# A change to a kernel

A Trainium2 kernel in raw Bass. Each change is traced through the code before it is run; then its result is given, and at the end why.

## The inputs

The reference program's inputs, by name, type and shape:

~~~text
x: float32 [32, 128, 128]
ctx_1024: float32 [32, 128, 128]
mask_1x1xSxS2_ik0: int32 [1, 1, 128, 128]
L0_attn_Wq: float32 [128, 128]
L0_attn_bq: float32 [128]
L0_attn_Wk: float32 [32, 128]
L0_attn_bk: float32 [32]
L0_attn_Wv: float32 [32, 128]
L0_attn_bv: float32 [32]
L0_attn_Wo: float32 [128, 128]
L0_attn_bo: float32 [128]
L0_xattn_w_q: float32 [128, 128]
L0_xattn_b_q: float32 [128]
L0_xattn_w_k: float32 [128, 128]
L0_xattn_b_k: float32 [128]
L0_xattn_w_v: float32 [128, 128]
L0_xattn_b_v: float32 [128]
L0_xattn_w_o: float32 [128, 128]
L0_xattn_b_o: float32 [128]
L0_ffn_sg_w: float32 [256, 128]
L0_ffn_su_w: float32 [256, 128]
L0_ffn_sd_w: float32 [128, 256]
L0_ffn_router_w: float32 [8, 128]
L0_ffn_routing_bias: float32 [8]
L0_ffn_wg: float32 [8, 256, 128]
L0_ffn_wu: float32 [8, 256, 128]
L0_ffn_wd: float32 [8, 128, 256]
L1_attn_Wq: float32 [1024, 128]
L1_attn_Wk: float32 [1024, 128]
L1_attn_Wv: float32 [1024, 128]
L1_attn_Wo: float32 [128, 1024]
L1_attn_rel_bias: float32 [32, 16]
L1_xattn_Wq: float32 [128, 128]
L1_xattn_bq: float32 [128]
L1_xattn_Wk: float32 [128, 128]
L1_xattn_bk: float32 [128]
L1_xattn_Wv: float32 [128, 128]
L1_xattn_bv: float32 [128]
L1_xattn_Wo: float32 [128, 128]
L1_xattn_bo: float32 [128]
L1_ffn_router_w: float32 [128, 8]
L1_ffn_w1: float32 [8, 128, 128]
L1_ffn_w2: float32 [8, 128, 128]
L1_ffn_shared_gate_up: float32 [128, 256]
L1_ffn_shared_down: float32 [128, 128]
L1_ffn_shared_gate_w: float32 [128, 1]
~~~

## The kernel

This version passes the check below. Parts that the changes do not touch are left out, as marked.

~~~python
from contextlib import ExitStack
from dataclasses import dataclass
from typing import Callable
import numpy as np
import concourse.bass as bass
from concourse import mybir
ALU = mybir.AluOpType
ACT = mybir.ActivationFunctionType
AX = mybir.AxisListType
F32 = mybir.dt.float32
F32R = mybir.dt.float32r
BF16 = mybir.dt.bfloat16
I32 = mybir.dt.int32
B, S, D = 32, 128, 128
H, HD = 16, 8
G = 2
# ... lines 17 to 51 left out
def need(engine, semaphore, value):
    if isinstance(value, int) and value <= 0:
        return
    engine.wait_ge(semaphore, value)
# ... lines 56 to 58 left out
class Semaphores:
# ... lines 60 to 75 left out
    def clear(self):
        with self.nc.Block() as block:
            @block.gpsimd
            def _(pool):
# ... lines 80 to 82 left out
class Stage:
    def __init__(self, semaphores, name):
        self.semaphores, self.name = semaphores, name
    def __call__(self, label):
        self.semaphores.made.append(self.semaphores.nc.alloc_semaphore(f"{self.name}_{label}"))
        return self.semaphores.made[-1]
    def keep(self, label):
        self.semaphores.kept.append(self.semaphores.nc.alloc_semaphore(f"{self.name}_{label}"))
        return self.semaphores.kept[-1]
# ... lines 92 to 128 left out
class Prepare:
# ... lines 130 to 142 left out
    def sources(self, found):
        return [(staging[:, cut], source[:, cut]) for staging, source, *_ in found for cut in self.cuts(source.shape[1])]
    def n_early(self):
        return sum(len(self.cuts(source.shape[1])) for _, source, *_ in self.splits[:self.LATE])
    def load(self, engine, step, of_steps, pieces, loaded):
        each = -(-len(pieces) // of_steps)
        for staging, source in pieces[step * each:(step + 1) * each]:
            engine.dma_start(staging, source).then_inc(loaded, 16)
    def spread_bias(self, engine, by_rel_stored):
        source, by_rel_dram, _ = self.by_rel
        copies = KVH * S // D
        engine.dma_start(by_rel_dram.ap().rearrange("h (p i) r -> (h p) i r", i=copies), source[:].unsqueeze(1).to_broadcast([D, copies, RELS])).then_inc(by_rel_stored, 16)
    def load_bias(self, sp, by_rel_stored, bias_loaded):
        _, by_rel_dram, bias = self.by_rel
        sp.wait_ge(by_rel_stored, 16)
        for h in range(KVH):
            sp.dma_start(bias[:, h % 2, h // 2, :], bass.AP(by_rel_dram, h * S * RELS + S - 1, [[RELS - 1, S], [1, S]])).then_inc(bias_loaded, 16)
        sp.wait_ge(bias_loaded, 16 * KVH)
    def take_hi(self, nc, act, i, early_loaded, late_loaded, hi_made):
# ... lines 162 to 165 left out
        whole, hi, _ = self.split_pieces()[i]
# ... lines 167 to 171 left out
    def fold(self, nc, pool, i, folds_loaded, fold_step):
        staging, _, halves, total, factor = self.folds[i]
# ... lines 174 to 182 left out
class Norm:
# ... lines 184 to 201 left out
    def finish(self, nc, pool, slot, batch, n, var_ready, count, finished, step=None, moments=None, var_eps=None):
        ring, these, plain = slice(slot, slot + n), bass.ds(batch, n), slice(0, n)
# ... lines 204 to 211 left out
    def normalise(self, nc, out, x_sb, batch):
        one = bass.ds(batch, 1)
# ... lines 214 to 216 left out
def row(x_sb, batch):
    return x_sb[:, bass.ds(batch, 1), :].rearrange("s a d -> s (a d)")
# ... lines 219 to 287 left out
def head_attention(nc, sem, name, x_sb, norm, ident, identb, QK, layers, mask, scale, prepare, opening, make_lead, staging, make_follow, handed):
    with ExitStack() as ctx:
        tiles = ExitStack()
        def sb(label, shape, dt=F32):
            return tiles.enter_context(nc.sbuf_tensor(f"{name}_{label}", shape, dt))
        def psum(label, shape, dt=F32):
            return tiles.enter_context(nc.psum_tensor(f"{name}_{label}", shape, dt))
# ... lines 295 to 301 left out
        NL = len(layers)
        NB_ALL, NG_ALL = NL * B, NL * NG
        kv_src = [source for _, source in layers]
# ... lines 305 to 307 left out
        xn = sb("xn", [S, G, D])
# ... lines 309 to 326 left out
        if masked:
            mask_in = sb("mask_in", [S, 2, S], I32)
            keep = sb("keep", [S, 2, S])
# ... lines 330 to 336 left out
        loaded, qk_loaded = [sem(f"loaded{i}") for i in range(NL)], [sem(f"qk_loaded{i}") for i in range(NL)]
# ... lines 338 to 352 left out
        qk_stored = [sem.keep(f"qk_stored{p}") for p in range(2)]
# ... lines 354 to 387 left out
        def normed(engine, group):
            engine.wait_ge(rstd_ready, norm.SLOTS // G + NG_ALL - NG + (group + 1) * MG // G)
# ... lines 390 to 413 left out
        def load_vo_weights(engine, i):
            w = layers[i][0]
            for dst, src in ((wv, w["v"]), (wo, w["o"]), (bv, w["bv"]), (bo, w["bo"])):
                engine.dma_start(dst[i][:], src).then_inc(loaded[i], 16)
        def sp_program(sp):
# ... lines 419 to 429 left out
            if masked:
                sp.dma_start(mask_in[:, 0, :], mask[0]).then_inc(loaded[0], 16)
                sp.dma_start(mask_in[:, 1, :], mask[1]).then_inc(loaded[0], 16)
# ... lines 433 to 435 left out
            def emit(t):
# ... lines 437 to 444 left out
                if t.has(-2 * LA, 2 * NG_ALL - 1 - 2 * LA):
# ... lines 446 to 454 left out
                    for lo, hi in WINDOWS:
                        n = (hi - lo) * HD
                        source = bass.AP(qk_dram[p], half * HH * GT, [[H * GT, n], [(PARTS + lo) * D * GT, 2], [1, HH * GT]])
# ... lines 458 to 460 left out
                if kv_src[to] is not None and t.k % 2 == 0 and t.has(-2 * FA, 2 * NG_ALL - 4 - 2 * FA):
# ... lines 462 to 466 left out
                    sp.dma_start(kvT[p][:], kv_src[to][:, bass.ds(t.group(GT, (FA + 1 - to * NG) * GT), GT)]).then_inc(kv_loaded[p], 16)
                if t.reg is None and prepare.splits and t.k in LATE_LOAD:
                    if t.k == LATE_LOAD[0]:
                        sp.wait_ge(prep_lo, Prepare.PIECES)
                    prepare.load(sp, LATE_LOAD.index(t.k), len(LATE_LOAD), prepare.late(), prep_late)
# ... lines 472 to 479 left out
        def pool_program(pool):
# ... lines 481 to 521 left out
            def emit(t):
# ... lines 523 to 525 left out
                if not even and t.has(1 - 2 * FA, 2 * NG_ALL - 1 - 2 * FA):
                    split(t)
                    of = layer_of(t, FA)
                    if t.k == 2 * (of * NG - FA) + 1:
                        pool.wait_ge(loaded[of], 16 * LOADS)
                    pool.wait_ge(xn_ready, t.group(1, FA + 1))
                    xg = x_sb[:, bass.ds(t.group(G, (FA - of * NG) * G), G), :]
# ... lines 533 to 553 left out
        def dve_program(dve):
# ... lines 555 to 559 left out
            def read_masks():
                nc.vector.memset(ones[:], 1.0).then_inc(mask_step, 1)
                dve.wait_ge(loaded[0], 16 * LOADS)
                nc.vector.tensor_scalar(keep[:], mask_in[:], 0.0, None, ALU.not_equal).then_inc(mask_step, 1)
                dve.wait_ge(mask_step, 2)
                nc.vector.tensor_reduce(row_any[:], keep[:, 0, :], AX.X, ALU.max).then_inc(mask_step, 1)
            def make_drops():
# ... lines 567 to 569 left out
                nc.vector.tensor_scalar(keep[:], keep[:], -1.0, 1e30, ALU.add, ALU.mult).then_inc(mask_step, 1)
                dve.wait_ge(mask_step, 6)
                nc.vector.tensor_scalar(drop_q[:], keep[:, 0, :], row_any[:, 0:1], None, ALU.mult).then_inc(mask_step, 1)
                nc.vector.tensor_tensor(drop_k[:], keep[:, 1, :], any_all[:], ALU.mult).then_inc(mask_step, 1)
                dve.wait_ge(mask_step, 8)
            def normalise(t):
# ... lines 576 to 583 left out
                for j in range(G):
                    last = norm.normalise(nc, xn[:, j, :], x_sb, t.group(G, (FA + 1 - layer_of(t, FA + 1) * NG) * G + j))
# ... lines 586 to 652 left out
        def act_program(act):
# ... lines 654 to 662 left out
            def emit(t):
# ... lines 664 to 702 left out
                if prev:
                    of = layer_at(t, -1)
                    if t.k == of * B + 1:
                        act.wait_ge(loaded[of], 16 * LOADS)
# ... lines 707 to 733 left out
        def pe_program(pe):
            if opening is not None:
                pe.wait_ge(opening.ident_step, 3)
            def count_masks():
                pe.wait_ge(mask_step, 3)
                nc.tensor.matmul(ps_xv[:, 0, 0:S], ones[:], keep[:, 1, :], start=True, stop=True).then_inc(mask_step, 1)
# ... lines 740 to 796 left out
            def transpose_x(t):
                pe.wait_ge(xn_ready, t.group(1, FA + 1))
                need(pe, v_ready, t.group(1, VA))
                for j in range(G):
                    last = nc.tensor.transpose(ps_xv[:, 0, j * S:(j + 1) * S], xn[:, j, :], ident[:])
# ... lines 802 to 814 left out
            def project_v(t):
                p, of = slot(t, VA), layer_of(t, VA)
                if t.k == 2 * (of * NG - VA):
                    pe.wait_ge(loaded[of], 16 * LOADS)
# ... lines 819 to 907 left out
def shared_heads(nc, sem, name, x_sb, norm, ident, folded, bias, ctx, bank_scores, bank_pT_v, bank_o, bank_xy, bank_k, bank_q):
    def sb(label, shape, dt=F32, side="left"):
        return ctx.enter_context(nc.sbuf_tensor(f"{name}_{label}", shape, dt, side=side))
    wq, wk, wv, wo = folded
    xn = sb("xn", [S, G, D], side="right")
# ... lines 913 to 951 left out
    def normalise(t):
        need(dve, xT_made, t.group(1, FG + 1))
        for j in range(G):
            last = norm.normalise(nc, xn[:, j, :], x_sb, t.group(G, (FG + 1) * G + j))
# ... lines 956 to 1023 left out
    def pe_step(t):
# ... lines 1025 to 1043 left out
        if front:
            pe.wait_ge(xn_ready, t.group(1, FG + 1))
            need(pe, x_done, t.batch(1, 0))
            for b in range(G):
                last = nc.tensor.transpose(ps_xy[:, b * S:(b + 1) * S], xn[:, b, :], ident[:])
# ... lines 1049 to 1085 left out
    def pe_early(front, part):
        if part == 0:
            pe.wait_ge(xn_ready, front + 1)
            need(pe, qk_ready, 2 * front)
            for b in range(G):
                last = nc.tensor.transpose(ps_k[:, 0, b * S:(b + 1) * S], xn[:, b, :], ident[:])
# ... lines 1092 to 1101 left out
MG = 4
NMG = B // MG
MT = MG * S
EXP = 8
SLOTS = 16
CHUNKS = (
    [(None, True)] * 2 + [(e, True) for e in range(EXP) for _ in range(2)],
# ... lines 1109 to 1142 left out
def experts(nc, sem, name, x_sb, norm, ident, QK, w, small, matrices, layer, out, ctx, normed, over):
# ... lines 1144 to 1147 left out
    n_up = sum(up for _, up in chunks)
# ... lines 1149 to 1152 left out
    def sb(label, shape, dt=F32, stack=ctx):
        return stack.enter_context(nc.sbuf_tensor(f"{name}_{label}", shape, dt))
# ... lines 1155 to 1162 left out
    cT_dram = nc.dram_tensor(f"{name}_cT_dram", (NMG, SLOTS, MG, S), F32).ap()
    share = [sb(f"share{p}", [128, rows, MG, S]) for p in range(2)]
    share_loaded = [sem(f"share_loaded{p}") for p in range(2)]
    def load_share(sp, p, group):
        sp.dma_start(share[p][:].rearrange("f e b t -> f (e b t)").unsqueeze(1),
                     cT_dram[bass.ds(group, 1), 0:rows, :, :].rearrange("g e b t -> g (e b t)").partition_broadcast(128)
# ... lines 1169 to 1171 left out
    xn = [spare[0][:, p].rearrange("s (a d) -> s a d", a=MG) for p in range(2)]
    xnT = [spare[1][:, p] for p in range(2)]
    combine = spare[2][:, 0].rearrange("s (g e b) -> s g e b", e=SLOTS, b=MG)
# ... lines 1175 to 1182 left out
    def psum(label, shape):
        return ctx.enter_context(nc.psum_tensor(f"{name}_{label}", shape, F32))
# ... lines 1185 to 1190 left out
    ps_tok = psum("ps_tok", [S, MG, D])
# ... lines 1192 to 1217 left out
    SECOND = {"logits": (0, 2), "squash": (0, 4), "find0": (0, 6), "mark0": (0, 8), "find1": (0, 9), "mark1": (0, 11), "write": (0, 12),
              "turn": (0, 14), "keep": (0, 15)} if sigmoid_top2 else {
              "logits": (0, 2), "squash": (0, 4), "find0": (0, 7), "mark0": (1, 0), "find1": (1, 2), "mark1": (1, 4), "write": (1, 5),
              "turn": (1, 7), "keep": (1, 8)}
    def second(t, c, stage):
        return t.reg is None and (t.k, c) == SECOND[stage]
    def half_of(h, n):
        return slice(h * n // 2, (h + 1) * n // 2)
# ... lines 1226 to 1233 left out
    def as_group(tile):
        return tile.rearrange("f (b t) -> f b t", b=MG)
# ... lines 1236 to 1238 left out
    def sp_rest(sp):
        def store_combine(h):
            sp.wait_ge(cT_ready, h + 1)
            sp.dma_start(cT_dram.rearrange("(q a) e b t -> (a e b) q t", a=2)[:, half_of(h, 4), :], combineT[:, half_of(h, 4), :]).then_inc(cT_stored, 16)
            sp.wait_ge(cT_stored, 16 * (h + 1))
        store_combine(0)
        for these, semaphore in ((slice(0, HEAD_ROWS), share_head), (slice(HEAD_ROWS, rows), share_loaded[0])):
            sp.dma_start(share[0][:, these].rearrange("f e b t -> f (e b t)").unsqueeze(1),
                         cT_dram[0:1, these, :, :].rearrange("g e b t -> g (e b t)").partition_broadcast(128)).then_inc(semaphore, 16)
        def emit(t):
# ... lines 1249 to 1258 left out
            if is_last and t.has(1, NMG):
                sp.wait_ge(x_added, t.batch(1, 1))
                apart(sp, t, turns_sp)
                these = bass.ds(t.batch(MG, -MG), MG)
# ... lines 1263 to 1266 left out
    def pool_front(pool, t):
        if t.k == -1:
            pool.sem_inc(xl_ready, 1)
        if t.has(0, NMG - 1):
            pool.wait_ge(xh_ready, t.batch(1, 2))
            tokens = bass.ds(t.batch(MT), MT)
            nc.gpsimd.tensor_tensor(xl[:, tokens], xnT[t.k % 2], xh[:, tokens].bitcast(F32), ALU.subtract).then_inc(xl_ready, 1)
    def pool_rest(pool):
        pool_front(pool, Turn(None, NMG - 1))
        over(pool)
        def emit(t):
            for c, (row, up) in enumerate(chunks):
                if not is_last and c in NORM_C and t.has(2, NMG + 1):
                    step = NORM_C.index(c)
# ... lines 1281 to 1283 left out
                    norm.finish(nc, pool, t.k % 2 * MG, t.batch(MG, -2 * MG), MG, var_ready, t.batch(1, -1), rstd_ready, step)
# ... lines 1285 to 1304 left out
    def dve_front(dve, t):
        if t.has(-1, NMG - 2):
            normed(dve, t.k + 1)
            need(dve, xT_made, t.batch(1, 0))
            for j in range(MG):
                last = norm.normalise(nc, xn[(t.k + 1) % 2][:, j, :], x_sb, t.batch(MG, MG + j))
# ... lines 1311 to 1319 left out
    def route_logits(dve, h):
        these = half_of(h, B)
# ... lines 1322 to 1328 left out
    def route_weigh(dve, h):
        these, gate = half_of(h, B), combine[:, half_of(h, NMG), EXP, :]
# ... lines 1331 to 1337 left out
    def route_find(dve, h, choice):
        these = half_of(h, B)
        source, top = (probs, others)[choice][:, these], best[:, choice, these]
# ... lines 1341 to 1343 left out
    def route_mark(dve, h, choice):
        these = half_of(h, B)
        mark = chosen[:, choice, these]
        did(nc.vector.tensor_reduce(place[:, these], hit[:, these], AX.X, ALU.max))
        did(nc.vector.tensor_tensor(mark, hit[:, these], per_token(place[:, these]), ALU.is_equal))
        if choice == 0:
            did(nc.vector.tensor_tensor(others[:, these], probs[:, these], mark, ALU.subtract))
            did(nc.vector.tensor_tensor(others[:, these], others[:, these], mark, ALU.subtract))
    def route_write(dve, h):
        these, groups = half_of(h, B), half_of(h, NMG)
        by_expert = combine[:, groups, 0:EXP, :].rearrange("s g e b -> s g b e")
        weight = probs[:, these].rearrange("s (g b) e -> s g b e", b=MG)
        did(nc.vector.tensor_tensor(hit[:, these], chosen[:, 0, these], chosen[:, 1, these], ALU.add))
        if sigmoid_top2:
# ... lines 1358 to 1360 left out
            factor = total[:, these].rearrange("s (g b) -> s g b", b=MG).unsqueeze(3).to_broadcast([S, NMG // 2, MG, EXP])
        else:
            factor = hit[:, these].rearrange("s (g b) e -> s g b e", b=MG)
# ... lines 1364 to 1377 left out
    def dve_rest(dve):
# ... lines 1379 to 1427 left out
        def emit(t):
            now, prev = t.has(0, NMG - 1), t.has(1, NMG)
            for c in range(C):
# ... lines 1431 to 1436 left out
                if prev and c == ADD_C:
                    dve.wait_ge(y_turned, t.batch(1, 1))
                    nc.vector.tensor_tensor(x_sb[:, bass.ds(t.batch(MG, -MG), MG), :], ps_tok[:], x_sb[:, bass.ds(t.batch(MG, -MG), MG), :],
                                            ALU.add).then_inc(x_added, 1)
                if not is_last and prev and c == ADD_C + 1:
                    dve.wait_ge(x_added, t.batch(1, 1))
                    apart(dve, t, turns_dve)
                    for j in range(MG):
                        last = norm.take_stats(nc, x_sb, (t.k - 1) % 2 * MG + j, t.batch(MG, j - MG))
                    last.then_inc(stats_taken, 1)
                if not is_last and prev and c == ADD_C + 2:
# ... lines 1448 to 1451 left out
                    for j in range(MG):
                        last = norm.aggregate(nc, (t.k - 1) % 2 * MG + j)
# ... lines 1454 to 1456 left out
    def act_front(act, t):
# ... lines 1458 to 1460 left out
        if t.has(0, NMG - 1):
# ... lines 1462 to 1465 left out
            nc.scalar.copy(xh[:, bass.ds(t.batch(MT), MT)], ps_xT[:, t.k % 2, :]).then_inc(xh_ready, 1)
    def route_squash(act, h):
        these = half_of(h, B)
# ... lines 1469 to 1472 left out
        else:
            nc.scalar.activation(probs[:, these], others[:, these], ACT.Exp)
            nc.scalar.activation(combine[:, half_of(h, NMG), EXP, :], logits[:, these, EXP].rearrange("s (g b) -> s g b", b=MG), ACT.Exp,
                                 scale=-1.0).then_inc(squashed, 1)
    def keep_combine(act, h):
        act.wait_ge(cT_made, h + 1)
        nc.scalar.copy(combineT[:, half_of(h, 4), :], ps_cT[:, half_of(h, 4), :]).then_inc(cT_ready, 1)
    def act_route(act):
        route_squash(act, 0)
    def act_rest(act):
# ... lines 1483 to 1500 left out
        def emit(t):
            now, prev = t.has(0, NMG - 1), t.has(1, NMG)
            for c in range(C):
# ... lines 1504 to 1515 left out
                if second(t, c, "keep"):
                    keep_combine(act, 1)
        pair_steps(act, emit, FIRST, LOOP_FROM, LOOP_TO, LAST)
    def pe_front(pe, t):
# ... lines 1520 to 1522 left out
        if t.has(0, NMG - 1):
# ... lines 1524 to 1527 left out
            for j in range(MG):
                last = nc.tensor.transpose(ps_xT[:, t.k % 2, j * S:(j + 1) * S], xn[t.k % 2][:, j, :], ident[:])
            last.then_inc(xT_made, 1)
        if t.has(1, NMG):
# ... lines 1532 to 1534 left out
            for j in range(MG):
                last = nc.tensor.matmul(ps_logits[:, bass.ds(t.batch(MG, j - MG), 1), :].rearrange("s a e -> s (a e)"),
                                        xnT[(t.k - 1) % 2][:, j * S:(j + 1) * S], router[:], start=True, stop=True)
            last.then_inc(logits_made, 1)
    def pe_rest(pe):
# ... lines 1540 to 1545 left out
        def first_products(t, c, group):
            k = (t.k + group) * C + c
            tokens_hi, tokens_lo = (v[:, bass.ds(t.batch(MT, group * MT), MT)] for v in (xh, xl))
# ... lines 1549 to 1567 left out
        def emit(t):
            now, prev = t.has(0, NMG - 1), t.has(1, NMG)
            for c in range(C):
# ... lines 1571 to 1578 left out
                if prev and c == TURN_C:
                    pe.wait_ge(y_copied, t.batch(1, 1))
                    need(pe, x_added, t.batch(1, 0))
                    for j in range(MG):
# ... lines 1583 to 1586 left out
                if second(t, c, "turn"):
                    turn_combine(1)
        def turn_combine(h):
            pe.wait_ge(combined, h + 1)
            for q in (2 * h, 2 * h + 1):
                last = nc.tensor.transpose(ps_cT[:, q, :], combine[:, 2 * q:2 * q + 2].rearrange("s g e b -> s (g e b)"), ident[:])
            last.then_inc(cT_made, 1)
        pe.wait_ge(xl_ready, 2)
        for c in range(EARLY):
            first_products(Turn(None, FIRST), c, 1)
        pe.wait_ge(xh_ready, NMG - 1)
        turn_combine(0)
        for c in range(EARLY, LAG):
            first_products(Turn(None, FIRST), c, 1)
        pe_front(pe, Turn(None, NMG - 1))
        pair_steps(pe, emit, FIRST + 1, LOOP_FROM, LOOP_TO, LAST)
    return Follow(sp_start, None, None, sp_rest, None, pool_front, pool_rest, dve_front, dve_logits, dve_choose, dve_combine, dve_rest,
                  act_front, act_route, act_rest, pe_front, pe_rest)
W = S
HALF_B = B // 2
CLEARS = 13
PER_HALF = (HALF_B * S * 2 + EXP * (W - 1)) // W
COUNTS = 16
F = 256
def sparse_experts(nc, sem, name, x_sb, norm, ident, QK, w, small, matrices, ctx, normed, over, blank, ahead):
    def sb(label, shape, dt=F32, stack=ctx):
        return stack.enter_context(nc.sbuf_tensor(f"{name}_{label}", shape, dt))
    def psum(label, shape):
        return ctx.enter_context(nc.psum_tensor(f"{name}_{label}", shape, F32))
    router, router_bias, rank = small
    gate_up_hi, gate_up_lo, down = matrices
    xh, xl = sb("xh", [D, B * S], F32R), sb("xl", [D, B * S], F32R)
    xnT = [sb(f"xnT{p}", [D, MT]) for p in range(2)]
    logits = sb("logits", [S, B, EXP])
    probs = sb("probs", [S, B, EXP])
    hit = sb("hit", [S, B, EXP])
    others = sb("others", [S, B, EXP])
    chosen = sb("chosen", [S, 2, B, EXP])
    total, place, best = sb("total", [S, B]), sb("place", [S, B]), sb("best", [S, 2, B])
    many = sb("many", [S, 2, HALF_B + 1, EXP], BF16)
    tables = sb("tables", [S, COUNTS + EXP * EXP + PER_HALF + S])
    before, ones = sb("before", [S, S], BF16), sb("ones", [S, S], BF16)
    above = tables[:, 0:COUNTS]
    earlier = tables[:, COUNTS:COUNTS + EXP * EXP].rearrange("s (e i) -> s e i", e=EXP)
    starts = tables[:, COUNTS + EXP * EXP:COUNTS + EXP * EXP + PER_HALF]
    spare = [q[:, 0].rearrange("r h t -> r (h t)").bitcast(F32).rearrange("r (p c) -> r p c", p=2) for q in QK]
    xn = [spare[g // 2][:, g % 2].rearrange("s (a d) -> s a d", a=MG) for g in range(NMG)]
    more = sb("more", [S, EXP, COUNTS])
    tiles = sb("tiles", [S, EXP])
    base_of = sb("base_of", [S, EXP, EXP])
    base = sb("base", [S, EXP])
    where = sb("where", [S, HALF_B, EXP])
    slot = sb("slot", [S, 2, HALF_B])
    index = sb("index", [S, 2, B], I32)
    weight = sb("weight", [S, 2, B])
    ended = sb("ended", [S, PER_HALF, EXP])
    tile_of = sb("tile_of", [S, PER_HALF])
    expert_of = sb("expert_of", [S, 2, PER_HALF], I32)
    act_out = [sb(f"act_out{p}", [S, F]) for p in range(3)]
    hidden = [sb(f"hidden{p}", [S, F]) for p in range(3)]
    hT_hi = [sb(f"hT_hi{p}", [128, F], F32R) for p in range(3)]
    hT_lo = [sb(f"hT_lo{p}", [128, F], F32R) for p in range(3)]
    xs = [sb(f"xs{p}", [S, D]) for p in range(RING)]
    rh = [sb(f"rh{p}", [D, W], F32R) for p in range(3)]
    rl = [sb(f"rl{p}", [D, W], F32R) for p in range(3)]
    y_sb = [sb(f"y_sb{p}", [S, D]) for p in range(RING)]
    GATHERS = 8
    gathered = [sb(f"gathered{p}", [S, D]) for p in range(GATHERS)]
    stats, moments, var_eps = sb("stats", [S, B, 6]), sb("moments", [S, B, 2]), sb("var_eps", [S, B])
    xs_dram = [nc.dram_tensor(f"{name}_xs_dram{h}", (PER_HALF * W, D), F32).ap() for h in range(2)]
    y_dram = [nc.dram_tensor(f"{name}_y_dram{h}", (PER_HALF * W, D), F32).ap() for h in range(2)]
    ps_y0 = psum("ps_y0", [S, MT])
    ps_xT = psum("ps_xT", [D, 2, MT])
    ps_gu = psum("ps_gu", [S, 2, 2 * F])
    ps_hT = psum("ps_hT", [128, 2, MT])
    ps_y1 = psum("ps_y1", [S, MT])
    ps_y = [ps_y1, ps_y0]
    ps_logits = ps_y0[:].rearrange("s (b e) -> s b e", e=SLOTS)
    ps_where = [ps_xT[:, h, 0:(HALF_B + 1) * EXP].rearrange("s (b e) -> s b e", e=EXP) for h in range(2)]
    small_loaded, preset, blanked, cleared = sem("small_loaded"), sem("preset"), sem("blanked"), sem("cleared")
    xn_ready, xT_made, xnT_ready, xh_ready, xl_ready = sem("xn_ready"), sem("xT_made"), sem("xnT_ready"), sem("xh_ready"), sem("xl_ready")
    logits_made, route_step, squashed, marked = sem("logits_made"), sem("route_step"), sem("squashed"), sem("marked")
    counted, placed, mapped = sem("counted"), sem("placed"), sem("mapped")
    scattered = [sem.keep(f"scattered{h}") for h in range(2)]
    xs_loaded = [sem(f"xs_loaded{p}") for p in range(RING)]
    rT_made, rh_ready, rl_ready = sem("rT_made"), sem("rh_ready"), sem("rl_ready")
    first_done, act_ready, hidden_ready, hT_made = sem("first_done"), sem("act_ready"), sem("hidden_ready"), sem("hT_made")
    hi_ready, lo_ready, last_done, half_added, y_out = sem("hi_ready"), sem("lo_ready"), sem("last_done"), sem("half_added"), sem("y_out")
    y_stored = [sem(f"y_stored{p}") for p in range(RING)]
    loaded = [sem.keep(f"gathered{p}") for p in range(GATHERS)]
    mixed, stats_taken, moments_ready, var_ready, rstd_ready = sem("mixed"), sem("stats_taken"), sem("moments_ready"), sem("var_ready"), sem("rstd_ready")
    SHARED = 32
    ROUTED = 2 * PER_HALF
    UNITS_ALL = B + ROUTED
    TURN_IN, LAG, TURN_H = 5, 3, 1
    FIRST, LAST = -LAG, UNITS_ALL
    SECOND = {"logits": 0, "squash": 1, "find0": 3, "mark0": 4, "find1": 5, "mark1": 6, "count": 7, "place": 8, "map": 10}
    MIX_FROM, MIX_EACH = SHARED + PER_HALF + 6, 2
    LEAD_UNIT, LEAD_ALONE, LEAD_MIX = UNITS_ALL - 13, -3, -2
    LEAD_TURNS = {B - 6: 3, B - 4: 5, B - 2: 7}
    LEAD_FRONT, ONE_TURN = (LEAD_UNIT, LEAD_UNIT + 6), LEAD_UNIT
    def routed(u):
        return SHARED <= u < SHARED + ROUTED
    def batch_of(u):
        return u if u < SHARED else u - ROUTED
    def unit_of(b):
        return b if b < SHARED else b + ROUTED
    def exists(u):
        return 0 <= u < UNITS_ALL
    def half_of(u):
        return (u - SHARED) // PER_HALF
    def xT_of(u):
        n = u - SHARED
        return ps_xT[:, 0 if u >= ONE_TURN else n % 2, 0:W]
    def rows_of(dram, u):
        j = (u - SHARED) % PER_HALF
        return dram[half_of(u)][j * W:(j + 1) * W]
    def stored_of(u):
        return (u - SHARED) // RING + 1
    def half(h, n):
        return slice(h * n // 2, (h + 1) * n // 2)
    def sp_start(sp):
        for dst, src in ((router, w["router"]), (router_bias, w["router_bias"]), (rank, w["rank"])):
            sp.dma_start(dst[:], src).then_inc(small_loaded, 16)
    def sp_tables(sp):
        sp.wait_ge(xnT_ready, 2)
        sp.dma_start(tables[:], w["tables"]).then_inc(small_loaded, 16)
    def pool_blank(pool):
        nc.gpsimd.memset(blank, 0.0).then_inc(blanked, 1)
    def sp_clear(sp, i):
        if i == 0:
            sp.wait_ge(blanked, 1)
        n = 6 * B
        for dram in xs_dram:
            to = dram.rearrange("(p r) d -> p (r d)", p=S).rearrange("p (k n) -> p k n", n=n)
            sp.dma_start(to[:, 2 * i:2 * i + 2, :], blank.unsqueeze(1).to_broadcast([S, 2, n])).then_inc(cleared, 16)
    def sp_rest(sp):
        over(sp)
        for u in range(SHARED - 8, UNITS_ALL + 1):
            n = u + 8
            if exists(n) and routed(n):
                sp.wait_ge(scattered[half_of(n)], 16 * 2 * HALF_B)
                need(sp, rT_made, n - SHARED - RING + 1)
                sp.dma_start(xs[n % RING][:], rows_of(xs_dram, n)).then_inc(xs_loaded[n % RING], 16)
            n = u - 1
            if exists(n) and routed(n):
                sp.wait_ge(y_out, n + 1)
                sp.dma_start(rows_of(y_dram, n), y_sb[n % RING][:]).then_inc(y_stored[n % RING], 16)
    def pool_front(pool, t):
        if t.k == -1:
            pool.sem_inc(xl_ready, 1)
        if t.has(0, NMG - 1):
            pool.wait_ge(xh_ready, t.batch(1, 2))
            tokens = bass.ds(t.batch(MT), MT)
            nc.gpsimd.tensor_tensor(xl[:, tokens], xnT[t.k % 2][:], xh[:, tokens].bitcast(F32), ALU.subtract).then_inc(xl_ready, 1)
    def pool_rest(pool):
        def finish(i):
            pool.wait_ge(moments_ready, norm.SLOTS * (i + 1))
            norm.finish(nc, pool, norm.SLOTS * i, norm.SLOTS * i, norm.SLOTS, var_ready, i + 1, rstd_ready, None, moments, var_eps)
        over(pool)
        ahead.lead.pool(At(None, ahead.steps()[0]))
        pool.wait_ge(cleared, 32 * CLEARS)
        for h in range(2):
            pool.wait_ge(placed, h + 1)
            pool.wait_ge(xn_ready, NMG // 2 * (h + 1))
# ... lines 1752 to 1760 stand in the diff
                last = max(u for u in range(SHARED, SHARED + (h + 1) * PER_HALF) if u % RING == p)
                pool.wait_ge(y_stored[p], 16 * stored_of(last))
            for b in range(h * HALF_B, (h + 1) * HALF_B):
                if b == h * HALF_B + 9:
# ... lines 1765 to 1775 stand in the diff
                finish(1)
        for k in range(max(LEAD_TURNS.values()) + 1, ahead.steps().stop):
            ahead.lead.pool(At(None, k))
        finish(3)
        pool.wait_ge(rstd_ready, 4)
    def dve_front(dve, t):
        if t.has(-1, NMG - 2):
            normed(dve, t.k + 1)
            for j in range(MG):
                last = norm.normalise(nc, xn[t.k + 1][:, j, :], x_sb, t.batch(MG, MG + j))
            last.then_inc(xn_ready, 1)
    step = 0
    def did(ins):
        nonlocal step
        step += 1
        ins.then_inc(route_step, 1)
        nc.vector.wait_ge(route_step, step)
    def per_token(v):
        return v.unsqueeze(2).to_broadcast([S, HALF_B, EXP])
    def route_logits(dve, h):
        these = half(h, B)
        dve.wait_ge(logits_made, 1 + (h + 1) * NMG // 2)
        nc.vector.tensor_tensor(logits[:, these], ps_logits[:, these, 0:EXP], router_bias[:, 0:EXP].unsqueeze(1).to_broadcast([S, HALF_B, EXP]),
                                ALU.add).then_inc(squashed, 1)
    def route_find(dve, h, choice):
        these = half(h, B)
        source, top = (probs, others)[choice][:, these], best[:, choice, these]
        if choice == 0:
            dve.wait_ge(squashed, 2 * h + 2)
        did(nc.vector.tensor_reduce(top, source, AX.X, ALU.max))
        did(nc.vector.tensor_tensor(hit[:, these], source, per_token(top), ALU.is_equal))
        did(nc.vector.tensor_tensor(hit[:, these], hit[:, these], rank[:].unsqueeze(1).to_broadcast([S, HALF_B, EXP]), ALU.mult))
    def route_mark(dve, h, choice):
        these = half(h, B)
        mark = chosen[:, choice, these]
        did(nc.vector.tensor_reduce(place[:, these], hit[:, these], AX.X, ALU.max))
        did(nc.vector.tensor_tensor(mark, hit[:, these], per_token(place[:, these]), ALU.is_equal))
        if choice == 0:
            did(nc.vector.tensor_tensor(others[:, these], probs[:, these], mark, ALU.subtract))
            did(nc.vector.tensor_tensor(others[:, these], others[:, these], mark, ALU.subtract))
    def route_count(dve, h):
        these = half(h, B)
        nc.vector.tensor_tensor(many[:, h, 0:HALF_B, :], chosen[:, 0, these], chosen[:, 1, these], ALU.add).then_inc(marked, 1)
    def route_place(dve, h):
        these = half(h, B)
        dve.wait_ge(counted, h + 1)
        if h == 0:
            dve.wait_ge(cleared, 32 * CLEARS)
        did(nc.vector.tensor_tensor(more[:], ps_where[h][:, HALF_B, :].unsqueeze(2).to_broadcast([S, EXP, COUNTS]),
                                    above.unsqueeze(1).to_broadcast([S, EXP, COUNTS]), ALU.is_gt))
        did(nc.vector.tensor_reduce(tiles[:], more[:], AX.X, ALU.add))
        did(nc.vector.tensor_tensor(base_of[:], tiles[:].unsqueeze(1).to_broadcast([S, EXP, EXP]), earlier, ALU.mult))
        did(nc.vector.tensor_reduce(base[:], base_of[:], AX.X, ALU.add))
        did(nc.vector.tensor_tensor(where[:], ps_where[h][:, 0:HALF_B, :], base[:].unsqueeze(1).to_broadcast([S, HALF_B, EXP]), ALU.add))
        for choice in range(2):
            did(nc.vector.tensor_tensor(hit[:, these], where[:], chosen[:, choice, these], ALU.mult))
            did(nc.vector.tensor_reduce(slot[:, choice], hit[:, these], AX.X, ALU.add))
        nc.vector.tensor_copy(index[:, :, these], slot[:]).then_inc(placed, 1)
    def route_map(dve, h):
        these = half(h, B)
        did(nc.vector.tensor_scalar(tiles[:], tiles[:], float(W), None, ALU.mult))
        did(nc.vector.tensor_tensor(base[:], base[:], tiles[:], ALU.add))
        did(nc.vector.tensor_tensor(ended[:], base[:].unsqueeze(1).to_broadcast([S, PER_HALF, EXP]),
                                    starts.unsqueeze(2).to_broadcast([S, PER_HALF, EXP]), ALU.is_le))
        did(nc.vector.tensor_reduce(tile_of[:], ended[:], AX.X, ALU.add))
        did(nc.vector.tensor_scalar(tile_of[:], tile_of[:], float(EXP - 1), None, ALU.min))
        nc.vector.tensor_scalar(expert_of[:, h, :], tile_of[:], 1.0, None, ALU.add).then_inc(mapped, 1)
        did(nc.vector.tensor_tensor(total[:, these], best[:, 0, these], best[:, 1, these], ALU.add))
        did(nc.vector.reciprocal(total[:, these], total[:, these]))
        did(nc.vector.tensor_tensor(weight[:, :, these], best[:, :, these], total[:, these].unsqueeze(1).to_broadcast([S, 2, HALF_B]), ALU.mult))
    def dve_logits(dve):
        nc.vector.memset(many[:], 0.0).then_inc(preset, 1)
        nc.vector.memset(ones[:], 1.0).then_inc(preset, 1)
        dve.wait_ge(small_loaded, 64)
        nc.vector.tensor_copy(before[:], tables[:, COUNTS + EXP * EXP + PER_HALF:]).then_inc(preset, 1)
        dve.wait_ge(preset, 3)
        route_logits(dve, 0)
    def dve_choose(dve):
        route_find(dve, 0, 0)
        route_mark(dve, 0, 0)
# ... lines 1856 to 1859 left out
    def dve_rest(dve):
# ... lines 1861 to 1886 left out
        def mix(b):
            dve.wait_ge(y_out, unit_of(b) + 1)
            for choice in range(2):
                n = 2 * b + choice
                dve.wait_ge(loaded[n % GATHERS], 16 * (n // GATHERS + 1))
                if choice == 1:
                    dve.wait_ge(mixed, n)
                nc.vector.scalar_tensor_tensor(row(x_sb, b), gathered[n % GATHERS][:], weight[:, choice, b:b + 1], row(x_sb, b), ALU.mult, ALU.add).then_inc(mixed, 1)
# ... lines 1895 to 1898 left out
        for u in range(FIRST, LAST + 1):
# ... lines 1900 to 1924 left out
            if (u - MIX_FROM) % MIX_EACH == 0 and 0 <= u - MIX_FROM < MIX_EACH * HALF_B:
# ... lines 1926 to 1932 left out
        for k in range(LEAD_ALONE, ahead.steps().stop):
# ... lines 1934 to 1936 left out
            if 0 <= k - LEAD_MIX < HALF_B:
                mix(HALF_B + k - LEAD_MIX)
        dve.wait_ge(moments_ready, B)
        dve.wait_ge(rstd_ready, 4)
    def act_front(act, t):
# ... lines 1942 to 1944 left out
        if t.has(0, NMG - 1):
# ... lines 1946 to 1949 left out
            nc.scalar.copy(xh[:, bass.ds(t.batch(MT), MT)], ps_xT[:, t.k % 2, :]).then_inc(xh_ready, 1)
# ... lines 1951 to 1988 left out
    def pe_front(pe, t):
# ... lines 1990 to 1992 left out
        if t.has(0, NMG - 1):
            pe.wait_ge(xn_ready, t.batch(1, 1))
            need(pe, xh_ready, t.batch(1, 0))
            for j in range(MG):
                last = nc.tensor.transpose(ps_xT[:, t.k % 2, j * S:(j + 1) * S], xn[t.k][:, j, :], ident[:])
            last.then_inc(xT_made, 1)
        if t.has(1, NMG):
# ... lines 2000 to 2002 left out
            for j in range(MG):
                last = nc.tensor.matmul(ps_logits[:, bass.ds(t.batch(MG, j - MG), 1), :].rearrange("s a e -> s (a e)"),
                                        xnT[(t.k - 1) % 2][:, j * S:(j + 1) * S], router[:], start=True, stop=True)
            last.then_inc(logits_made, 1)
    def pe_rest(pe):
        over(pe)
        expert = {}
        def first_products(u):
            if routed(u):
# ... lines 2012 to 2014 left out
                expert[u] = pe.value_load(expert_of[0:1, half_of(u), n % PER_HALF:n % PER_HALF + 1], min_val=1, max_val=EXP)
                high, low = (m[:, bass.ds(expert[u] * 4, 4), :].rearrange("d a f -> d (a f)") for m in (gate_up_hi, gate_up_lo))
                pe.wait_ge(rl_ready, n + 1)
                x_hi, x_lo = rh[n % 3][:], rl[n % 3][:]
            else:
                high, low = (m[:, 0:4, :].rearrange("d a f -> d (a f)") for m in (gate_up_hi, gate_up_lo))
                b = batch_of(u)
                pe.wait_ge(xl_ready, 2 + b // MG)
# ... lines 2023 to 2034 left out
        def last_products(u):
# ... lines 2036 to 2040 left out
            for c in range(2):
                at = bass.ds(expert[u] * 2 + c, 1) if routed(u) else slice(c, c + 1)
# ... lines 2043 to 2055 left out
        def count(h):
# ... lines 2057 to 2060 left out
            for b in range(HALF_B):
                last = nc.tensor.matmul(ps_where[h][:, b + 1:, :], ones[:], many[:, h, b, :].unsqueeze(1).to_broadcast([S, HALF_B - b, EXP]),
                                        start=False, stop=b == HALF_B - 1, skip_group_check=True)
# ... lines 2064 to 2089 left out
def decoder(nc, a, out):
    scale = HD ** -0.5
    with ExitStack() as ctx:
# ... lines 2093 to 2101 left out
        def heads(sem, name, layers, mask, prepare, opening, make_lead, staging, make_follow):
            names = ("q", "k", "v", "o", "bq", "bk", "bv", "bo")
            return head_attention(nc, sem, name, x_sb, norm, ident, identb, QK, [({c: a[f"{layer}_{c}"] for c in names}, kv) for layer, kv in layers],
                           mask, scale, prepare, opening, make_lead, staging, make_follow, None if make_lead is None else handed)
        def counts(layer):
            n = len(CHUNKS[layer])
            return {"gate": n, "up": sum(up for _, up in CHUNKS[layer]), "down": n}
        def matrices(stack, layer):
# ... lines 2110 to 2112 left out
            return [sb(stack, f"experts{layer}_{kind}_{part}", [128, n, 128], F32R)
                    for kind, n in counts(layer).items() for part in ("hi", "lo")]
        def splits(staging, layer, made):
# ... lines 2116 to 2123 left out
            return [(whole[i % Prepare.LATE][:, 0:n], a[f"experts{layer}_{kind}"], *made[2 * i:2 * i + 2])
                    for i, (kind, n) in enumerate(counts(layer).items())]
        def router_tiles(stack, layer):
            return [sb(stack, f"experts{layer}_{c}", [D, n]) for c, n in (("router", SLOTS), ("router_bias", SLOTS), ("rank", EXP))]
        def mixture(sem, layer, small, made):
            name = f"experts{layer}"
            def follow(stack, normed, over, blank):
                w = {c: a[f"{name}_{c}"] for c in ("router", "router_bias", "rank")}
# ... lines 2132 to 2136 left out
        with ExitStack() as shared:
            folded = [sb(shared, f"shared1_{c}", [D, FEAT]) for c in "qkvo"]
            with ExitStack() as first:
                made = matrices(first, 0)
                small = router_tiles(first, 0)
                with ExitStack() as staging:
                    by_rel = sb(staging, "by_rel", [D, RELS])
                    by_rel_dram = nc.dram_tensor("by_rel_dram", (KVH, S, RELS), F32)
# ... lines 2145 to 2164 left out
        with nc.Block() as block:
            @block.sync
            def _(sp):
# ... lines 2168 to 2172 left out
            def _(pool):
# ... lines 2174 to 2180 left out
            def _(dve):
# ... lines 2182 to 2185 left out
            def _(act):
# ... lines 2187 to 2190 left out
            def _(pe):
# ... lines 2192 to 2270 left out
~~~

## The check

Each version is built for the chip and then run in the instruction-level simulator with its race detector on. The run must end, and the outputs must be finite and agree with the reference within bounds. A version can fail by a data race, a semaphore race, a deadlock, NaN or inf, wrong values, a read of memory that it has not written, or a refusal by the build. The simulator fills memory that was never written with NaN and refuses most reads of bytes that still belong to an earlier tile.

## Change 1, to the kernel above

~~~diff
--- before.py
+++ after.py
@@ -1752,9 +1752,9 @@
             for b in range(h * HALF_B, (h + 1) * HALF_B):
                 if b == 2:
                     pool_front(pool, Turn(None, NMG - 1))
-                if b > h * HALF_B:
-                    pool.wait_ge(scattered[h], 16 * 2 * (b - h * HALF_B))
                 for choice in range(2):
+                    sent = 2 * (b - h * HALF_B) + choice
+                    need(pool, scattered[h], 16 * (sent - 1))
                     pool.indirect_dma_start(xs_dram[h], bass.IndirectOffsetOnAxis(index[:, choice, b:b + 1], 0), xn[b // MG][:, b % MG, :], None).then_inc(scattered[h], 16)
         for h in range(2):
             for p in range(RING):
@@ -1765,11 +1765,10 @@
                     finish(2 * h)
                 if b in LEAD_TURNS:
                     ahead.lead.pool(At(None, LEAD_TURNS[b]))
-                for n in range(2 * b - 2, 2 * b):
-                    if n >= 0:
-                        pool.wait_ge(loaded[n % GATHERS], 16 * (n // GATHERS + 1))
                 for choice in range(2):
                     n = 2 * b + choice
+                    if n >= 2:
+                        pool.wait_ge(loaded[(n - 2) % GATHERS], 16 * ((n - 2) // GATHERS + 1))
                     need(pool, mixed, n - GATHERS + 1)
                     pool.indirect_dma_start(gathered[n % GATHERS][:], None, y_dram[h], bass.IndirectOffsetOnAxis(index[:, choice, b:b + 1], 0)).then_inc(loaded[n % GATHERS], 16)
             if h == 0:
~~~

### Trace

1. The hunks in order.
   - Hunk 1, scatter loop: the per-batch wait on `scattered[h]` is removed. A wait per choice, `need(pool, scattered[h], 16 * (sent - 1))`, is added. It touches `scattered[h]`, `xs_dram[h]`, `xn` and `index`.
   - Hunk 2, gather loop: the two waits per batch on `loaded[...]` for `2b-2` and `2b-1` become one wait per choice for `n-2`. It touches `loaded[0..7]`, `gathered[0..7]` and `y_dram[h]`.
   No tile, shape, bank or operand changes, so no space sum is needed.

2. Hunk 1 before the change. `HALF_B` is 16, so each half issues 32 indirect DMAs, each with `.then_inc(scattered[h], 16)`.
   - At half 0, b = 1 the old wait is 32, with exactly two DMAs issued, so 32 is their whole total. At b = 2 it is 64 with four issued, and at b = 15 it is 480 with thirty issued.
   - Every value equals everything issued so far, so no subset of increments can meet it. Two DMAs were in flight, but the wait always collected both.

3. Hunk 1 after the change, first trips, h = 0.
   - b = 0, choice 0: sent = 0, value -16, and `need` returns without a wait. Choice 1: sent = 1, value 0, no wait. DMAs 0 and 1 are now in flight.
   - b = 1, choice 0: sent = 2, value 16. The issued total is 32 and nothing has waited for either DMA.
   Question: which increments can bring the semaphore to 16? DMA 0's sixteen can, DMA 1's sixteen can, or a mixture. For two DMAs in flight on one semaphore, the Trainium skill's DMA page says such a wait can pass before the earlier one has landed, because the later one's early engine completions fill the count. It prescribes one semaphore per in-flight slot.

4. Could something else order DMA 0 before DMA 1? Both are issued from Pool, hence on the software path, and use one queue. The same page says that descriptors start in order but are pipelined, that a later completion does not guarantee that the earlier write has finished, and that nothing orders DMAs across the sixteen engines. Issue order therefore closes nothing. No other Pool wait stands between the two issues at b = 0.

5. Middle trip, b = 8, choice 1: sent = 17, value 256. Seventeen DMAs can have contributed 272, so the wait is one DMA short of the issued total. DMA 16 can supply part of the 256 while DMA 15 is still short.
   Last trip, b = 15, choice 1: sent = 31, value 480 with 496 issued; the same.
   Half 1 uses `scattered[1]` and starts again at sent = 0, so it repeats the pattern. Every wait from sent = 2 is ambiguous, thirty per half.

6. Does the ambiguity also break data? The scatters write routed slots of `xs_dram[h]` and read `xn`, and two were already in flight in the old order. The consumer in `sp_rest` waits `sp.wait_ge(scattered[half_of(n)], 16 * 2 * HALF_B)`, which is 512, the full total of 32 DMAs. Nothing reads rows from `xs_dram` before all of them have landed, so that data closes. The fault lies in the wait itself: different increments can meet it.

7. Hunk 2, first trips. n = 0 and 1 have no wait. n = 2 waits `loaded[0]` at 16, n = 3 waits `loaded[1]` at 16, and n = 9 waits `loaded[7]` at 16.
   n = 10 waits `loaded[0]` at 32, which is DMA 8. Only DMAs 0 and 8 have used `loaded[0]` by then, so 32 is its whole total. n = 63 waits `loaded[5]` at 128, which is DMA 61 = 5 + 7·8, the eighth on that slot. DMA n+6, the next on the slot of n-2, is never issued before this wait. Each value is unambiguous.

8. Is a `gathered` slot overwritten early? `need(pool, mixed, n - GATHERS + 1)` still stands: n = 8 needs mixed ≥ 1, so DMA 0's slot has been consumed. At n = 32 the half changes and the wait is for DMA 30 on `loaded[6]` at 64, its fourth use.
   Deadlock is a further question. Every wait asks for increments of a DMA that Pool has already issued, so no cycle is added. The removed waits for `2b-1` at choice 0 now come at choice 1, before n = 2b+1.

9. Weighing. The gather hunk holds, because each slot has its own semaphore. The scatter hunk lets two DMAs share `scattered[h]` in flight and waits for one fewer than was issued, first at sent = 2 with value 16. That is present on every schedule. The remaining doubt is whether the detector treats two DMAs of one queue as completing in order; the ordering given for this path does not support that. The forecast is a semaphore race on `scattered[0]` at the second batch of the first half.

Verdict before the run: it fails with a semaphore race (chance of passing: 14 in 100).

### Result

The version failed with a semaphore race.

~~~text
SemaphoreRace: Pool (I-2682) waits for semaphore $194 experts0_scattered0 >= 16, which can be met by Pool (I-2676) (incremented it to 16) and also by Pool (I-2679) (incremented it to 32): on hardware the wait may pass after either.
~~~

## Trying a fix

Steps 3 and 9 found this fault: at sent = 2 the wait `experts0_scattered0 >= 16` has two issued DMAs behind it, I-2676 and I-2679 in the message. A repair must give each DMA in flight its own semaphore; indexing the existing pair by `choice` does so without allocating more.

~~~diff
--- before.py
+++ after.py
@@ -1726,5 +1726,6 @@
             n = u + 8
             if exists(n) and routed(n):
-                sp.wait_ge(scattered[half_of(n)], 16 * 2 * HALF_B)
+                for choice in range(2):
+                    sp.wait_ge(scattered[choice], 16 * HALF_B * (half_of(n) + 1))
                 need(sp, rT_made, n - SHARED - RING + 1)
                 sp.dma_start(xs[n % RING][:], rows_of(xs_dram, n)).then_inc(xs_loaded[n % RING], 16)
@@ -1754,7 +1755,6 @@
                     pool_front(pool, Turn(None, NMG - 1))
                 for choice in range(2):
-                    sent = 2 * (b - h * HALF_B) + choice
-                    need(pool, scattered[h], 16 * (sent - 1))
-                    pool.indirect_dma_start(xs_dram[h], bass.IndirectOffsetOnAxis(index[:, choice, b:b + 1], 0), xn[b // MG][:, b % MG, :], None).then_inc(scattered[h], 16)
+                    need(pool, scattered[choice], 16 * b)
+                    pool.indirect_dma_start(xs_dram[h], bass.IndirectOffsetOnAxis(index[:, choice, b:b + 1], 0), xn[b // MG][:, b % MG, :], None).then_inc(scattered[choice], 16)
         for h in range(2):
             for p in range(RING):
~~~

Before batch b issues on `scattered[choice]`, exactly b DMAs have used it, so 16 * b is its whole total. SP's 256 per semaphore covers the first half; batch 16 adds to it only after Pool's own wait at 256, hence after the counted increments. SP's 512 is the final total. Pool waits only for issued DMAs, so no cycle appears. The new risk is a left-out use of `scattered` by half, or a second fault in the gather loop. Chance of passing: 88 in 100.

The patched version passed the check.

The run confirms that the scatter waits and SP's two waits pass the check; the patched version was not run on a chip. Whether a left-out line still uses `scattered` by half cannot be seen here; the pass shows only that the check objects to none. The patch cures the ambiguous wait and keeps two scatters in flight. It gives up a little overlap: at b = 16, `16 * b` is 256, where the change let the second half's first two scatters go without a wait. "A repair must" holds only for keeping the change's rolling overlap, a wait for one scatter while the next is still in flight: waiting for all issued increments, as before the change with two scatters in flight, also closes the fault.

## Why change 1 failed

The deciding rule starts from the Trainium skill's DMA page: DMAs in flight that share a semaphore can fill each other's count, and the page prescribes one semaphore per in-flight slot; where the uncounted increments are ordered neither after the wait nor after the counted ones, as here, each slot needs its own or the wait has to ask for all that had been issued.

Before the change the semaphore was shared too, but the wait `16 * 2 * (b - h * HALF_B)` asked for all that had been issued.

On a chip (not run) the wait really could pass early. In the printed lines it only paces scatters, and `sp_rest` waits for the full 512 before loading rows, so wrong data is unlikely; the objection is likely the checker's alone.

The trace in hindsight. The forecast was right. Step 3 decided it, and step 4 rightly refused to read completion order into the queue. Recounted, steps 5, 7 and 8 hold: 256 against 272, 480 against 496, and 32 and 128 on `loaded`. The result settles step 9's doubt whether the detector treats two scatters of one queue as completing in order: for this wait on their shared semaphore it does not. The patched version keeps the gather hunk unchanged and passes, which supports steps 7 and 8 under the check, though no run tested that hunk alone. Step 8's consumption of `gathered` slots in order rests partly on left-out vector lines.

To carry over. When a wait may pass while a DMA is still in flight on the same semaphore, compare the waited value with the total that can have been issued on it by then. If it is smaller, ask whether the uncounted increments are ordered after the wait or after the counted ones. If they are ordered after neither, wait for everything issued or give each in-flight slot its own semaphore.
